# A change to a kernel

A Trainium2 kernel in raw Bass for eight cores. Each change is traced through the code before it is run; then its result is given, and at the end why.

## The inputs

From the reference program:

~~~python
kernel_name = 'mk_decoder_postln_d1_seqx_r8_706d42'
~~~

The reference program's inputs, by name, type and shape, before any split over the cores:

~~~text
x: float32 [4, 256, 256]
ctx_1024: float32 [4, 256, 128]
L0_attn_Wq: float32 [2048, 256]
L0_attn_Wk: float32 [1024, 256]
L0_attn_Wv: float32 [1024, 256]
L0_attn_Wo: float32 [256, 2048]
L0_attn_q_norm_w: float32 [128]
L0_attn_k_norm_w: float32 [128]
L0_xattn_in_proj_w: float32 [256, 128]
L0_xattn_conv_w: float32 [256, 1, 4]
L0_xattn_conv_b: float32 [256]
L0_xattn_x_proj_w: float32 [40, 256]
L0_xattn_dt_proj_w: float32 [256, 8]
L0_xattn_dt_proj_b: float32 [256]
L0_xattn_A_log: float32 [256, 16]
L0_xattn_D: float32 [256]
L0_ffn_c_fc: float32 [256, 1024]
L0_ffn_c_proj: float32 [256, 1024]
~~~

## The kernel

This version passes the check below. Parts that the changes do not touch are left out, as marked.

~~~python
import concourse.bass as bass
from concourse import mybir
from contextlib import ExitStack
B, L, HID = 4, 256, 256
P = 128
CORES = 8
HEADS, KV_HEADS, HD = 16, 8, 128
REP = HEADS // KV_HEADS
CTX = 128
DI, NS, RANK, TAPS = 256, 16, 8, 4
FF = 1024
LT = L // P
HC = HID // P
DC = DI // P
FC = FF // P
GW = (REP + 2) * HD
BC = 2 * NS
STEPS = KV_HEADS
PAD = TAPS - 1
OWN = L // (CORES // B)
SN = NS * DC // STEPS
QUARTERS = NS // SN
CHUNKS = QUARTERS * DC
RMS_EPS, LN_EPS, Q_EPS = 1e-6, 1e-5, 1e-5
SCALE = float(HD) ** -0.5
LEVELS = 255.0
ROUND = 1.5 * 2.0 ** 23
MASKED = -1e30
PART_SCALE = 1024.0
RING = 4
WARM_UP = (30, 44)
FILL = (48, 24, 16, 7, 7, 14, 14, 8, 40)
WHOLE = 1
SPLIT = range(WHOLE, 5)
CHUNKS_AT = [[], [], [0], [1], [2], [3]]
LATE = 6
PARAMS = (("in_projT", DI), ("conv_w", DC * TAPS), ("conv_b", DC), ("x_projT", DC * (BC + RANK)), ("dt_b", DC),
          ("d_skip", DC), ("a_log", DC * NS), ("q_norm", 1), ("k_norm", 1), ("half_flags", 2))
PARAM_WIDTH = sum(w for _, w in PARAMS)
def decoder_layer(nc, x, xT, ctxT, params, dt_projT, w_qkvT, w_oT, c_fc, c_projT, out):
    f32, f32r, bf16, f16 = mybir.dt.float32, mybir.dt.float32r, mybir.dt.bfloat16, mybir.dt.float16
    ALU = mybir.AluOpType
    ACT = mybir.ActivationFunctionType
    AX = mybir.AxisListType
    ctx = ExitStack()
    with ctx:
        def sb(name, shape, dt=f32):
            return ctx.enter_context(nc.sbuf_tensor(name, shape, dt))
        def sem(name):
            return ctx.enter_context(nc.semaphore(name))
# ... lines 51 to 59 left out
        fc_sb, pr_sb = [w_sb[:, r:r + RING // 2].rearrange("p r c n -> p (r c n)").rearrange("p (c n) -> p c n", c=c)
                        for r, c in ((0, HC), (RING // 2, FC))]
# ... lines 62 to 89 left out
        A = sb("A", [P, DC, NS])
# ... lines 91 to 93 left out
        dBu = sb("dBu", [P, 2, SN, L])
# ... lines 95 to 108 left out
        rsinv = sb("rsinv", [P, 2, LT * REP])
        probs = sb("probs", [P, 2, LT, REP, L])
# ... lines 111 to 120 left out
        w1r, w1q = [rounded16[0].bitcast(d).rearrange("p (c n) -> p c n", c=HC) for d in (bf16, f16)]
        w2q = rounded16[1].bitcast(bf16).rearrange("p (c n) -> p c n", c=FC)
# ... lines 123 to 136 left out
        winv = sb("winv", [P, 2])
# ... lines 138 to 145 left out
        PA = ctx.enter_context(nc.psum_tensor("PA", [P, 2, 512], f32))
        PB = ctx.enter_context(nc.psum_tensor("PB", [P, 2, 512], f32))
        PC = ctx.enter_context(nc.psum_tensor("PC", [P, 2, 512], f32))
        mx = PB[:, 1, L:L + LT * REP]
        totals = [PB[:, 1, L + 8:L + 9], PC[:, 1, 0:1]]
        PD = ctx.enter_context(nc.psum_tensor("PD", [P, 2, 512], f32))
        b_dram = nc.dram_tensor("b_scratch", [NS, L], f32, kind="Internal").ap()
        c_dram = nc.dram_tensor("c_scratch", [NS, OWN], f32, kind="Internal").ap()
# ... lines 154 to 190 left out
        dt_ready = sem("dt_ready")
        du_ready = sem("du_ready")
        expA_ready = sem("expA_ready")
        A_ready = sem("A_ready")
        dA_free = sem("dA_free")
        dA_ready = sem("dA_ready")
        dBu_ready = sem("dBu_ready")
        late_dBu_ready = sem("late_dBu_ready")
        prod_ready = sem("prod_ready")
        y_added = sem("y_added")
        y_paired = [sem(f"y{i}_paired") for i in range(DC)]
        y_summed = [sem(f"y{i}_summed") for i in range(DC)]
        y_ready = sem("y_ready")
        proj_done = sem("proj_done")
# ... lines 205 to 215 left out
        qkT_done = sem("qkT_done")
        qT_ready = sem("qT_ready")
        kT_ready = sem("kT_ready")
# ... lines 219 to 222 left out
        rsinv_ready = sem("rsinv_ready")
        normed = sem("normed")
# ... lines 225 to 228 left out
        last_rsinv = sem("last_rsinv")
        last_normed = sem("last_normed")
# ... lines 231 to 238 left out
        abs_summed = sem("abs_summed")
        wscale_ready = sem("wscale_ready")
        winv_ready = sem("winv_ready")
        up_scale_ready = sem("up_scale_ready")
        factor_ready = sem("factor_ready")
        w_scaled = [sem(f"w{k + 1}_scaled") for k in range(2)]
        w_rounded = [sem(f"w{k + 1}_rounded") for k in range(2)]
# ... lines 246 to 276 left out
        def probsT(s, c):
            return PB[:, 0, :] if s + 1 == STEPS and c == 0 else PD[:, c, :]
        def input_of(eng, k):
            q, i = k // DC, k % DC
            eng.wait_ge(bc_loaded[q], 32)
            eng.wait_ge(du_ready, (i + 1) * 2)
            eng.wait_ge(dA_free, k + 1)
            eng.tensor_tensor(dBu[:, k % 2], du[:, i].unsqueeze(1).to_broadcast([P, SN, L]),
                              b_all[:, q * SN:(q + 1) * SN], ALU.mult)\
                .then_inc(late_dBu_ready if k == LATE else dBu_ready, 1)
        def sum_states(eng, i):
            eng.wait_ge(y_added, CHUNKS - DC - (DC - 1 - i))
            half = SN // 2
            eng.tensor_tensor(y_acc[:, i, 0:half], y_acc[:, i, 0:half], y_acc[:, i, half:], ALU.add)\
                .then_inc(y_paired[i], 1)
            eng.wait_ge(y_paired[i], 1)
            eng.tensor_tensor(y_sum[:, i], y_acc[:, i, 0], y_acc[:, i, 1], ALU.add).then_inc(y_summed[i], 1)
        def weights_split(eng, g):
            if g == WHOLE:
                eng.wait_ge(first_split, 2)
            else:
                eng.wait_ge(w_split, g - WHOLE)
        def weights_read(eng, g):
            if g in SPLIT:
                weights_split(eng, g)
            else:
                eng.wait_ge(proj_done, (g + 1) * LT)
        def reach(eng, s, value):
            if value > 0:
                eng.wait_ge(s, value)
        block = ctx.enter_context(nc.Block())
        @block.sync
        def _(sp):
            sp.dma_start(par[:, :], params).then_inc(par_in, 16)
            sp.dma_start(ctx_sb[:, :], ctxT).then_inc(ctx_in, 16)
            sp.dma_start(xT_sb[:, :, :], xT).then_inc(xT_in, 16)
            def load_weights(g):
                if g >= RING:
                    weights_read(sp, g - RING)
                sp.dma_start(w_sb[:, g % RING], w_qkvT[g]).then_inc(w_in[g], 16)
            for g in range(2):
                load_weights(g)
            sp.dma_start(dtw_sb[BC:, :], dt_projT).then_inc(dtw_in, 16)
            for g in range(2, STEPS):
                load_weights(g)
            sp.wait_ge(xdbl_ready, 1)
            sp.dma_start(b_dram, xdbl[0:NS, :]).then_inc(bc_stored, 16)
            sp.dma_start(c_dram, xdbl[NS:BC, L - OWN:]).then_inc(bc_stored, 16)
            sp.wait_ge(bc_stored, 32)
            for q in range(QUARTERS):
                rows = slice(q * SN, (q + 1) * SN)
                sp.dma_start(b_all[:, rows], b_dram[rows].partition_broadcast(P)).then_inc(bc_loaded[q], 16)
                sp.dma_start(c_all[:, rows], c_dram[rows].partition_broadcast(P)).then_inc(bc_loaded[q], 16)
            sp.dma_start(wo_sb[:, :, :], w_oT).then_inc(wo_in, 16)
            sp.dma_start(x_sb[:, :, :], x).then_inc(x_in, 16)
            for k, (w, src, rows) in enumerate(((fc_sb, c_fc, HC // 2), (pr_sb, c_projT, FC // 2))):
                for h in range(2):
                    weights_read(sp, RING + 2 * k + h)
                    sp.dma_start(w[:, h * rows:(h + 1) * rows], src[:, h * rows:(h + 1) * rows])\
                        .then_inc(ffn_in[k][h], 16)
            sp.wait_ge(xn_ready[2], 1)
            sp.dma_start(out, x3[:, 0]).then_inc(stored, 16)
            sp.wait_ge(stored, 16)
        @block.gpsimd
        def _(pool):
            nc.gpsimd.memset(ident[:, :], 0.0).then_inc(zeroed, 1)
            nc.gpsimd.memset(ident16[:, :], 0.0).then_inc(zeroed, 1)
            nc.gpsimd.memset(mask16[:, :], 0.0).then_inc(zeroed, 1)
            for k in range(2):
                nc.gpsimd.memset(dA[:, k, :, 0:1], 0.0).then_inc(dA_free, 1)
            pool.wait_ge(zeroed, 3)
            for m in (ident, ident16):
                nc.gpsimd.affine_select(out=m[:, :], in_=m[:, :], compare_op=ALU.not_equal, fill=1.0, base=0,
                                        pattern=[[-1, P]], channel_multiplier=1).then_inc(const_ready, 1)
            nc.gpsimd.affine_select(out=mask16[:, :], in_=mask16[:, :], compare_op=ALU.is_gt, fill=MASKED, base=0,
                                    pattern=[[1, P]], channel_multiplier=-1).then_inc(const_ready, 1)
            pool.wait_ge(const_ready, 3)
            pool.wait_ge(par_in, 16)
            for t in range(LT):
                nc.gpsimd.tensor_scalar(flag_ident[:, t], ident16[:, :], flags[:, t:t + 1], 1.0, ALU.mult, ALU.mult)\
                    .then_inc(flag_ready, 1)
            def split_weights(g):
                pool.wait_ge(w_in[g], 16)
                if g >= WHOLE + 2:
                    pool.wait_ge(proj_done, (g - 1) * LT)
                nc.gpsimd.tensor_scalar(w_parts[0][:, g % 2], w_sb[:, g % RING], 1.0, 1.0, ALU.mult, ALU.mult)\
                    .then_inc(w_high, 1)
                pool.wait_ge(w_high, g - WHOLE)
                nc.gpsimd.tensor_tensor(w_parts[1][:, g % 2], w_sb[:, g % RING], w_parts[0][:, g % 2].bitcast(f32),
                                        ALU.subtract).then_inc(w_split, 1)
            for g in range(WHOLE + 1, 4):
                split_weights(g)
            def normalize(s):
                pool.wait_ge(rsinv_ready, s + 1)
                for t in range(LT):
                    for j in range(REP):
                        last = nc.gpsimd.tensor_scalar(probs[:, s % 2, t, j], probs[:, s % 2, t, j],
                                                       rsinv[:, s % 2, t * REP + j:t * REP + j + 1], 1.0,
                                                       ALU.mult, ALU.mult)
                last.then_inc(normed, 1)
            def add_y(k):
                if k >= DC:
                    pool.wait_ge(prod_ready, k + 1)
                    reach(pool, y_added, k - 2 * DC + 1)
                    nc.gpsimd.tensor_tensor(y_acc[:, k % DC], y_acc[:, k % DC], prod[:, k % 2], ALU.add)\
                        .then_inc(y_added, 1)
            for s in range(STEPS - 2):
                for k in CHUNKS_AT[s - 1] if s >= 1 else []:
                    add_y(k)
                normalize(s)
                if s + 4 in SPLIT:
                    split_weights(s + 4)
            add_y(3)
            input_of(pool, LATE)
            for k in range(4, CHUNKS):
                add_y(k)
            sum_states(pool, 1)
        @block.scalar
        def _(act):
            nc.scalar.preload_act_table_set("natural_log_exp_and_others")
            def take_qkv(s):
                reach(act, pv_done, s - 2)
                act.wait_ge(proj_done, s * LT + 1)
                nc.scalar.activation(qkv[:, s % 3, 0], PA[:, 0, :], ACT.Copy).then_inc(qkv_ready[0], 1)
            def squares(s, t):
                act.wait_ge(qkv_ready[t], s + 1)
                for j in range(REP + 1):
                    r = t * (REP + 1) + j
                    last = nc.scalar.activation(square[:, t, j], qkv[:, s % 3, t, j * HD:(j + 1) * HD], ACT.Square,
                                                accum_out=ssq[:, s % 2, r:r + 1])
                last.then_inc(ssq_ready, 1)
            def inverse_norms(s):
                act.wait_ge(eps_ready, 2)
                act.wait_ge(ssq_ready, (s + 1) * LT)
                nc.scalar.activation(lnr[:, s % 2], ssq[:, s % 2], ACT.Ln, scale=1.0 / HD, bias=eps_rms[:, :])\
                    .then_inc(ln_ready, 1)
                act.wait_ge(ln_ready, s + 1)
                nc.scalar.activation(rinv[:, s % 2], lnr[:, s % 2], ACT.Exp, scale=-0.5).then_inc(rinv_ready, 1)
            def norm(s):
                take_qkv(s)
                for t in range(LT):
                    squares(s, t)
                inverse_norms(s)
            def take_qT(s):
                act.wait_ge(qkT_done, s + 1)
                nc.scalar.activation(qT[:, :], PB[:, 0, :], ACT.Copy).then_inc(qT_ready, 1)
            def take_last_kT():
                act.wait_ge(wqk_ready, 1)
                act.wait_ge(qkT_done, STEPS)
                nc.scalar.activation(kT[:, :], PB[:, 1, 0:L], ACT.Copy, scale=wqk[:, 0:1]).then_inc(kT_ready, 1)
            def normalize(s):
                act.wait_ge(rsinv_ready, s + 1)
                for k in range(LT * REP):
                    p = probs[:, s % 2, k // REP, k % REP]
                    last = nc.scalar.activation(p, p, ACT.Copy, scale=rsinv[:, s % 2, k:k + 1])
                last.then_inc(normed, 1)
            def normalize_last():
                for t in range(LT):
                    act.wait_ge(last_rsinv, t + 1)
                    for j in range(REP):
                        k = t * REP + j
                        p = probs[:, (STEPS - 1) % 2, t, j]
                        nc.scalar.activation(p, p, ACT.Copy, scale=rsinv[:, (STEPS - 1) % 2, k:k + 1])\
                            .then_inc(last_normed, 1)
            def take_late_attn():
                s = STEPS - 2
                first = s * REP
                act.wait_ge(pv_done, s + 1)
                nc.scalar.activation(attnT[:, first:first + REP], PD[:, 0, :].rearrange("p (j l) -> p j l", j=REP),
                                     ACT.Copy).then_inc(attn_ready, 1)
            def take_pT(s, halves_of=(0,)):
                act.wait_ge(pT_done, s + 1)
                for c in halves_of:
                    nc.scalar.activation(pT[:, c], probsT(s, c), ACT.Copy).then_inc((pT_half0, pT_half1)[c], 1)
            def exponentials(s):
                if s + 1 < STEPS:
                    act.wait_ge(nbias_ready, s + 1)
                reach(act, pT_done, s - 1)
                for t in range(LT):
                    if s + 1 == STEPS:
                        act.wait_ge(last_nbias, t + 1)
                    for j in range(REP):
                        k = t * REP + j
                        r = t * (REP + 1) + j
                        last = nc.scalar.activation(probs[:, s % 2, t, j], PC[:, t, j * L:(j + 1) * L], ACT.Exp,
                                                    bias=nbias[:, s % 2, k:k + 1], scale=rinv[:, s % 2, r:r + 1],
                                                    accum_out=rowsum[:, s % 2, k:k + 1])
                    if s + 1 == STEPS:
                        last.then_inc(last_exp, 1)
                if s + 1 < STEPS:
                    last.then_inc(exp_done, 1)
            def decay(k, states=range(SN)):
                q, i = k // DC, k % DC
                act.wait_ge(dt_ready, i + 1)
                act.wait_ge(A_ready, 1)
                act.wait_ge(dA_free, k + 1)
                for n in states:
                    last = nc.scalar.activation(dA[:, k % 2, n, 1:], dt[:, i, 1:], ACT.Exp,
                                                scale=A[:, i, q * SN + n:q * SN + n + 1])
                if states[-1] + 1 == SN:
                    last.then_inc(dA_ready, 1)
            def sum_magnitudes(k, h):
                act.wait_ge(ffn_in[k][h], 16)
                w, q, rows = ((fc_sb, w1q, HC // 2), (pr_sb, w2q, FC // 2))[k]
                half = slice(h * rows, (h + 1) * rows)
                nc.scalar.activation(q[:, half], w[:, half], ACT.Abs, accum_out=asum[:, k, h:h + 1])\
                    .then_inc(abs_ready, 1)
            def scale_weights(k):
                w = (fc_sb, pr_sb)[k]
                act.wait_ge(winv_ready, k + 1)
                nc.scalar.activation(w, w, ACT.Copy, bias=ROUND, scale=winv[:, k:k + 1]).then_inc(w_scaled[k], 1)
            act.wait_ge(xT_in, 16)
            nc.scalar.activation(xT_parts[0][:, :, :], xT_sb[:, :, :], ACT.Copy).then_inc(x_split, 1)
            act.wait_ge(par_in, 16)
            act.wait_ge(in_done, 1)
            for k in range(TAPS):
                bias = cb_sb[:, 1:2] if k == 0 else 0.0
                nc.scalar.activation(taps[:, k], PC[:, 1, k:k + L], ACT.Identity, bias=bias,
                                     scale=cw_sb[:, 1, k:k + 1]).then_inc(tap_ready, 1)
            act.wait_ge(w_in[WHOLE], 16)
            nc.scalar.activation(w_parts[0][:, WHOLE % 2], w_sb[:, WHOLE], ACT.Copy).then_inc(first_split, 1)
            take_qkv(0)
            def silu_magnitude(i):
                act.wait_ge((tap_added, half_conv)[i], (TAPS, TAPS - 1)[i])
                nc.scalar.activation(sig[:, i], conv[:, i], ACT.Abs).then_inc(silu_abs, 1)
            def scale_k(s):
                act.wait_ge(rinv_ready, s + 1)
                for t in range(LT):
                    r = t * (REP + 1) + REP
                    k = qkv[:, s, t, REP * HD:(REP + 1) * HD]
                    last = nc.scalar.activation(k, k, ACT.Copy, scale=rinv[:, s, r:r + 1])
                last.then_inc(k_norm_ready, 1)
# ... lines 509 to 515 left out
            for i in range(DC):
                act.wait_ge(silu_abs, i + 1)
                nc.scalar.activation(sig[:, i], sig[:, i], ACT.Exp, scale=-1.0).then_inc(silu_exp, 1)
            take_qT(0)
            for i in range(DC):
                act.wait_ge(silu_exp, i + 1)
                nc.scalar.activation(sig[:, i], sig[:, i], ACT.Ln, bias=1.0).then_inc(silu_ln, 1)
            nc.scalar.activation(expA[:, :], alog_sb, ACT.Exp).then_inc(expA_ready, 1)
            squares(1, 0)
# ... lines 525 to 533 left out
            for i in range(DC):
                steps = PD[:, 1, i * L:(i + 1) * L]
                nc.scalar.activation(sp_n[:, i], steps, ACT.Abs, bias=dtb_sb[:, i:i + 1]).then_inc(sp_abs, 1)
                nc.scalar.activation(dt[:, i], steps, ACT.Relu, bias=dtb_sb[:, i:i + 1]).then_inc(sp_relu, 1)
            squares(2, 0)
            squares(2, 1)
            inverse_norms(2)
            act.wait_ge(sp_abs, DC)
            nc.scalar.activation(sp_e, sp_n, ACT.Exp, scale=-1.0).then_inc(sp_exp, 1)
            for s in range(1, STEPS - 1):
                if s > 1:
# ... lines 545 to 550 left out
                if s == 1:
                    act.wait_ge(sp_exp, 1)
                    nc.scalar.activation(sp_l, sp_e, ACT.Ln, bias=1.0).then_inc(sp_ln, 1)
                exponentials(s)
                take_qT(s + 1)
                if s == 2:
                    decay(0, range(SN // 2, SN))
                if 3 <= s < STEPS - 3:
                    for k in CHUNKS_AT[s + 1]:
                        decay(k)
                if s == STEPS - 4:
                    sum_magnitudes(0, 0)
                    sum_magnitudes(0, 1)
                if s == STEPS - 3:
                    decay(4)
                    decay(5)
                    sum_magnitudes(1, 0)
            take_last_kT()
            sum_magnitudes(1, 1)
            normalize(STEPS - 2)
            exponentials(STEPS - 1)
            take_pT(STEPS - 2)
            normalize_last()
            scale_weights(0)
            take_late_attn()
            decay(LATE)
            take_pT(STEPS - 1, range(2))
            decay(LATE + 1)
            for j in range(REP):
                act.wait_ge(last_pv, j + 1)
                nc.scalar.activation(attnT[:, HEADS - REP + j], PD[:, j, 0:L], ACT.Copy)\
                    .then_inc(last_attn, 1)
            def round_weights(k):
                act.wait_ge(w_scaled[k], 1)
                nc.scalar.activation((w1r, w2q)[k], (fc_sb, pr_sb)[k], ACT.Copy, bias=-ROUND)\
                    .then_inc(w_rounded[k], 1)
            round_weights(0)
            scale_weights(1)
            def rstd_of(k, tiles):
                act.wait_ge(mv_ready[k], tiles)
                nc.scalar.activation(lnv[:, k, 0:tiles], mv[:, k, 0:tiles, 1], ACT.Ln, bias=eps_ln[:, :])\
                    .then_inc(lnv_ready[k], 1)
                act.wait_ge(lnv_ready[k], 1)
                nc.scalar.activation(rstd[:, k, 0:tiles], lnv[:, k, 0:tiles], ACT.Exp, scale=-0.5)\
                    .then_inc(rstd_ready[k], 1)
            rstd_of(0, LT)
            act.wait_ge(rstd_ready[0], 1)
            nc.scalar.activation(gate_scale[:, :], rstd[:, 0], ACT.Copy, scale=-1.0).then_inc(gate_scale_ready, 1)
            for t in range(LT):
                nc.scalar.activation(gate_bias[:, t:t + 1], mv[:, 0, t, 0:1], ACT.Copy, scale=rstd[:, 0, t:t + 1])\
                    .then_inc(gate_scale_ready, 1)
            act.wait_ge(gate_scale_ready, LT + 1)
            for t in range(LT):
                nc.scalar.activation(gate[:, t], PA[:, t, 0:OWN], ACT.Exp, scale=gate_scale[:, t:t + 1],
                                     bias=gate_bias[:, t:t + 1]).then_inc(gate_exp, 1)
            act.wait_ge(gate_exp, LT)
            nc.scalar.activation(gate, gate, ACT.Ln, bias=1.0).then_inc(gate_ln, 1)
            act.wait_ge(gate_ln, 1)
            nc.scalar.activation(gate, gate, ACT.Exp, scale=-1.0).then_inc(gate_ready, 1)
            round_weights(1)
            rstd_of(1, 1)
            act.wait_ge(x2T_done, 1)
            nc.scalar.activation(parts[:, 0], PB[:, 1, 0:HID].rearrange("p (c n) -> p c n", c=HC), ACT.Copy,
                                 scale=PART_SCALE).then_inc(part1_ready, 1)
            act.wait_ge(factor_ready, 1)
            for h in range(2):
# ... lines 617 to 624 left out
            nc.scalar.activation(act_qT[:, 0:FC // 2].rearrange("p c n -> p (c n)"),
                                 PA[:, 1, :].bitcast(bf16)[:, 0:FF // 2], ACT.Copy).then_inc(act_qT_ready[0], 1)
            rstd_of(2, 1)
        @block.vector
        def _(dve):
# ... lines 630 to 633 left out
            def take_qkv(s):
                reach(dve, pv_done, s - 2)
                dve.wait_ge(proj_done, (s + 1) * LT)
                nc.vector.tensor_copy(qkv[:, s % 3, 1], PA[:, 1, :]).then_inc(qkv_ready[1], 1)
# ... lines 638 to 644 left out
            for k in range(TAPS):
# ... lines 646 to 649 left out
                else:
                    dve.wait_ge(tap_added, k)
                    nc.vector.scalar_tensor_tensor(conv[:, 0], src, cw_sb[:, 0, k:k + 1], conv[:, 0],
                                                   ALU.mult, ALU.add).then_inc(tap_added, 1)
            dve.wait_ge(first_split, 1)
            nc.vector.tensor_tensor(w_parts[1][:, WHOLE % 2], w_sb[:, WHOLE], w_parts[0][:, WHOLE % 2].bitcast(f32),
# ... lines 656 to 662 left out
            def take_k(s):
                dve.wait_ge(rinv_ready, s + 1)
                for t in range(LT):
                    r = t * (REP + 1) + REP
                    k = qkv[:, s % 3, t, REP * HD:(REP + 1) * HD]
                    last = nc.vector.tensor_scalar(k, k, rinv[:, s % 2, r:r + 1], None, ALU.mult)
                last.then_inc(k_norm_ready, 1)
            def take_kT(s):
                dve.wait_ge(qkT_done, s + 1)
                dve.wait_ge(wqk_ready, 1)
                nc.vector.tensor_scalar(kT[:, :], PB[:, 1, 0:L], wqk[:, 0:1], None, ALU.mult).then_inc(kT_ready, 1)
            def row_max(s):
                if s + 1 == STEPS:
                    for t in range(LT):
                        rows = slice(t * REP, (t + 1) * REP)
                        dve.wait_ge(last_scores, t + 1)
                        nc.vector.tensor_reduce(mx[:, rows], PC[:, t, :].rearrange("p (j k) -> p j k", j=REP), AX.X,
                                                ALU.max).then_inc(last_max, 1)
                        dve.wait_ge(last_max, t + 1)
                        nc.vector.scalar_tensor_tensor(nbias[:, s % 2, rows], mx[:, rows], -1.0,
                                                       rinv[:, s % 2, t * (REP + 1):t * (REP + 1) + REP],
                                                       ALU.mult, ALU.mult).then_inc(last_nbias, 1)
                    return
                dve.wait_ge(scores_done, s + 1)
                nc.vector.tensor_reduce(mx, PC[:, :, :].rearrange("p t (j k) -> p (t j) k", j=REP), AX.X,
                                        ALU.max).then_inc(mx_ready, 1)
                dve.wait_ge(mx_ready, s + 1)
                nc.vector.scalar_tensor_tensor(
                    nbias[:, s % 2].rearrange("p (t j) -> p t j", t=LT), mx.rearrange("p (t j) -> p t j", t=LT),
                    -1.0, rinv[:, s % 2].rearrange("p (t j) -> p t j", t=LT)[:, :, 0:REP], ALU.mult, ALU.mult)\
                    .then_inc(nbias_ready, 1)
            def take_pT(s):
                dve.wait_ge(pT_done, s + 1)
                nc.vector.tensor_copy(pT[:, 1], probsT(s, 1)).then_inc(pT_half1, 1)
            def take_attn(s):
                dve.wait_ge(pv_done, s + 1)
                attended = PD[:, 0, :].rearrange("p (j l) -> p j l", j=REP)
                nc.vector.tensor_copy(attnT[:, s * REP:(s + 1) * REP], attended).then_inc(attn_ready, 1)
            def scan(k):
                reach(dve, prod_ready, k)
                if k == LATE:
                    dve.wait_ge(late_dBu_ready, 1)
                else:
                    dve.wait_ge(dBu_ready, min(k + 1, CHUNKS - 1))
                dve.wait_ge(dA_ready, k + 1)
                nc.vector.tensor_tensor_scan(st[:, :, :].rearrange("p n l -> p (n l)"),
                                             dA[:, k % 2].rearrange("p n l -> p (n l)"),
                                             dBu[:, k % 2].rearrange("p n l -> p (n l)"), 0.0, ALU.mult, ALU.add)\
                    .then_inc(dA_free, 1)
            def output_of(k):
                q, i = k // DC, k % DC
                dve.wait_ge(dA_free, k + 3)
                reach(dve, y_added, k - DC - 1)
                dst = y_acc[:, i] if k < DC else prod[:, k % 2]
                nc.vector.tensor_tensor(dst, st[:, :, L - OWN:], c_all[:, q * SN:(q + 1) * SN], ALU.mult)\
                    .then_inc(prod_ready, 1)
            def silu_exponent():
                for i in range(DC):
                    dve.wait_ge(silu_ln, i + 1)
                    nc.vector.scalar_tensor_tensor(sig[:, i], conv[:, i], 0.0, sig[:, i], ALU.min, ALU.subtract)\
                        .then_inc(silu_log, 1)
            def silu():
                for i in range(DC):
                    dve.wait_ge(sig_ready, i + 1)
                    nc.vector.tensor_tensor(u[:, i], conv[:, i], sig[:, i], ALU.mult).then_inc(u_ready, 1)
            def take_xdbl():
                dve.wait_ge(xdbl_done, 1)
                nc.vector.tensor_copy(xdbl[:, :], PD[0:BC + RANK, 0, 0:L]).then_inc(xdbl_ready, 1)
            def softplus_lost():
                dve.wait_ge(sp_exp, 1)
                nc.vector.tensor_scalar(sp_w, sp_e, 1.0, -1.0, ALU.add, ALU.add).then_inc(sp_w1, 1)
                dve.wait_ge(sp_w1, 1)
                nc.vector.tensor_tensor(sp_n, sp_e, sp_w, ALU.subtract).then_inc(sp_lost, 1)
                dve.wait_ge(sp_lost, 1)
                dve.wait_ge(sp_relu, DC)
                nc.vector.tensor_tensor(dt[:, :, :], dt[:, :, :], sp_n, ALU.add).then_inc(sp_rest, 1)
            def softplus_log():
                dve.wait_ge(sp_ln, 1)
                nc.vector.scalar_tensor_tensor(sp_l, sp_w, 0.0, sp_l, ALU.is_gt, ALU.mult)\
                    .then_inc(sp_gate, 1)
            def softplus_sum():
                dve.wait_ge(sp_rest, 1)
                dve.wait_ge(sp_gate, 1)
                for i in range(DC):
                    nc.vector.tensor_tensor(dt[:, i], dt[:, i], sp_l[:, i], ALU.add).then_inc(dt_ready, 1)
            def dt_times_u():
                for i in range(DC):
                    dve.wait_ge(dt_ready, i + 1)
                    nc.vector.scalar_tensor_tensor(du[:, i, 0:L - OWN], dt[:, i, 0:L - OWN], flags[:, 0:1],
                                                   u[:, i, 0:L - OWN], ALU.mult, ALU.mult).then_inc(du_ready, 1)
                    nc.vector.tensor_tensor(du[:, i, L - OWN:], dt[:, i, L - OWN:], u[:, i, L - OWN:], ALU.mult)\
                        .then_inc(du_ready, 1)
            def magnitude_of(k):
                dve.wait_ge(abs_summed, k + 1)
                nc.vector.tensor_scalar(wscale[:, k:k + 1], totals[k], 1.0 / (HID * FF), Q_EPS,
                                        ALU.mult, ALU.max).then_inc(wscale_ready, 1)
                dve.wait_ge(wscale_ready, k + 1)
                nc.vector.reciprocal(winv[:, k:k + 1], wscale[:, k:k + 1]).then_inc(winv_ready, 1)
                if k == 0:
                    nc.vector.tensor_scalar(up_scale[:, :], wscale[:, 0:1], 1.0 / PART_SCALE, None, ALU.mult)\
                        .then_inc(up_scale_ready, 1)
                    dve.wait_ge(up_scale_ready, 1)
                    nc.vector.tensor_scalar(up_root[:, :], up_scale[:, :], LEVELS ** 0.5, None, ALU.mult)\
                        .then_inc(factor_ready, 1)
                else:
                    nc.vector.tensor_scalar(down_c[:, :], wscale[:, 1:2], 1.0 / LEVELS, None, ALU.mult)\
                        .then_inc(factor_ready, 1)
            def clip_weights(k):
                r, q = ((w1r, w1q), (w2q, w2q))[k]
                dve.wait_ge(w_rounded[k], 1)
                nc.vector.tensor_scalar(q, r, -1.0, 1.0, ALU.max, ALU.min).then_inc(ternary_ready, 1)
            take_qkv(1)
            take_kT(0)
# ... lines 776 to 780 left out
            def invert_sums(s):
                dve.wait_ge(exp_done, s + 1)
                nc.vector.reciprocal(rsinv[:, s % 2], rowsum[:, s % 2]).then_inc(rsinv_ready, 1)
            def invert_last_sums(t):
                s, rows = STEPS - 1, slice(t * REP, (t + 1) * REP)
                dve.wait_ge(last_exp, t + 1)
                nc.vector.reciprocal(rsinv[:, s % 2, rows], rowsum[:, s % 2, rows]).then_inc(last_rsinv, 1)
            for s in range(STEPS - 2):
                if s == 1 or s >= 4:
                    take_qkv(s + 1)
                row_max(s)
                if s > 0:
                    take_k(s + 1)
                if s == 0:
                    take_xdbl()
                else:
                    take_pT(s - 1)
                if s == 1:
                    softplus_lost()
                if s == 2:
                    dt_times_u()
                if s >= 2:
                    input_of(dve, CHUNKS_AT[s][0])
                take_kT(s + 1)
                if s == STEPS - 3:
                    magnitude_of(0)
                if s == 0:
                    nc.vector.tensor_copy(qT[:, :], PB[:, 0, :]).then_inc(qT_ready, 1)
                if s > 2:
                    scan(CHUNKS_AT[s][0])
                invert_sums(s)
                if s >= 1:
                    take_attn(s - 1)
                if s == 1:
                    softplus_log()
                    take_qkv(s + 2)
                    softplus_sum()
                if s == 2:
                    take_qkv(s + 2)
                    scan(CHUNKS_AT[s][0])
                if s >= 2:
                    output_of(CHUNKS_AT[s][0])
            take_qkv(STEPS - 1)
            row_max(STEPS - 2)
            take_k(STEPS - 1)
            take_pT(STEPS - 3)
            input_of(dve, 4)
            scan(4)
            invert_sums(STEPS - 2)
            take_attn(STEPS - 3)
            row_max(STEPS - 1)
            output_of(4)
            invert_last_sums(0)
            take_pT(STEPS - 2)
            invert_last_sums(1)
            input_of(dve, 5)
            scan(5)
            input_of(dve, LATE + 1)
            output_of(5)
            scan(LATE)
            magnitude_of(1)
            output_of(LATE)
            scan(LATE + 1)
            output_of(LATE + 1)
            def state_output(i):
                dve.wait_ge(y_summed[i], 1)
                nc.vector.scalar_tensor_tensor(y[:, i], u[:, i, L - OWN:], d_sb[:, i:i + 1], y_sum[:, i],
                                               ALU.mult, ALU.add).then_inc(y_ready, 1)
            def moments(k, t, src):
                nc.vector.bn_stats(stats[:, k, t], src[:, t]).then_inc(stats_ready[k], 1)
                dve.wait_ge(stats_ready[k], t + 1)
                nc.vector.bn_aggr(mv[:, k, t], stats[:, k, t]).then_inc(mv_ready[k], 1)
            def apply(k, t, src, dst, columns):
                return nc.vector.tensor_scalar(dst[:, t, columns], src[:, t, columns], mv[:, k, t, 0:1],
                                               rstd[:, k, t:t + 1], ALU.subtract, ALU.mult)
# ... lines 856 to 896 left out
            nc.vector.tensor_scalar(act_sq[:, halves[0]], act_sq[:, halves[0]], xinv[:, 0:1], ROUND,
                                    ALU.mult, ALU.add).then_inc(rounded[0], 1)
            for h in range(2):
                dve.wait_ge(rounded[h], 1)
# ... lines 901 to 917 left out
        def _(pe):
            def keep_warm(times):
                for _ in range(times):
                    nc.tensor.matmul(PD[:, 1, 0:P], warm[:, :], warm[:, :], start=True, stop=True)
# ... lines 922 to 937 left out
            def total_magnitude(k):
                pe.wait_ge(ones_ready, 1)
                pe.wait_ge(abs_ready, 2 * (k + 1))
                for h in range(2):
                    last = nc.tensor.matmul(totals[k], ones[:, :], asum[:, k, h:h + 1], start=(h == 0), stop=(h == 1))
                last.then_inc(abs_summed, 1)
            def transpose_qk(s):
                for t in range(LT):
                    pe.wait_ge(qkv_ready[t], s + 1)
                pe.wait_ge(k_norm_ready, s + 1)
                reach(pe, nbias_ready, s)
                if s == STEPS - 2:
                    total_magnitude(0)
                for j in range(REP + 1):
                    dst = PB[:, 0, j * L:(j + 1) * L] if j < REP else PB[:, 1, 0:L]
                    for t in range(LT):
                        last = nc.tensor.transpose(dst[:, t * P:(t + 1) * P], qkv[:, s % 3, t, j * HD:(j + 1) * HD],
                                                   ident[:, :])
# ... lines 956 to 970 left out
            def transpose_probs(s):
                if s + 1 < STEPS:
                    pe.wait_ge(normed, s + 1)
                else:
                    pe.wait_ge(last_normed, LT * REP)
                if s + 1 < STEPS:
                    reach(pe, attn_ready, s)
                for c in range(LT):
                    if s == 0 and c == 1:
                        pe.wait_ge(sp_abs, DC)
                        pe.wait_ge(sp_relu, DC)
                    for j in range(REP):
                        for t in range(LT):
                            last = nc.tensor.transpose(probsT(s, c)[:, j * L + t * P:j * L + (t + 1) * P],
                                                       probs[:, s % 2, t, j, c * P:(c + 1) * P], ident[:, :])
                last.then_inc(pT_done, 1)
            def attend(s):
                pe.wait_ge(pT_half0, s + 1)
                pe.wait_ge(pT_half1, s + 1)
                if s + 1 == STEPS:
                    pe.wait_ge(attn_ready, s)
                    for j in range(REP):
                        for c in range(LT):
                            last = nc.tensor.matmul(PD[:, j, 0:L], qkv[:, s % 3, c, (REP + 1) * HD:],
                                                    pT[:, c, j * L:(j + 1) * L], start=(c == 0), stop=(c == LT - 1))
                        last.then_inc(last_pv, 1)
                    return
                for c in range(LT):
                    last = nc.tensor.matmul(PD[:, 0, :], qkv[:, s % 3, c, (REP + 1) * HD:], pT[:, c],
                                            start=(c == 0), stop=(c == LT - 1))
                last.then_inc(pv_done, 1)
            def out_project(first, end):
                if first == 0:
                    pe.wait_ge(wo_in, 16)
                    pe.wait_ge(x_in, 16)
                    for t in range(LT):
                        pe.wait_ge(qkv_ready[t], STEPS)
                        nc.tensor.matmul(PA[:, t, 0:HID], ident[:, :], x_sb[:, t], start=True, stop=False)
                pe.wait_ge(attn_ready, min((end - 1) // REP + 1, STEPS - 1))
                for h in range(first, end):
                    if h >= HEADS - REP:
                        pe.wait_ge(last_attn, h - (HEADS - REP) + 1)
                    for t in range(LT):
                        tokens = slice(t * P, (t + 1) * P)
                        last = nc.tensor.matmul(PA[:, t, 0:HID], attnT[:, h, tokens], wo_sb[:, h], start=False,
                                                stop=(h == HEADS - 1))
                        if h + 1 == HEADS:
                            last.then_inc(wo_done, 1)
            def low_rank():
                for i in range(DC):
                    pe.wait_ge(u_ready, i + 1)
                    last = nc.tensor.matmul(PD[0:BC + RANK, 0, 0:L], xp_sb[:, i], u[:, i],
                                            start=(i == 0), stop=(i == DC - 1))
                last.then_inc(xdbl_done, 1)
            def time_steps():
                pe.wait_ge(xdbl_ready, 1)
                pe.wait_ge(dtw_in, 16)
                for i in range(DC):
                    last = nc.tensor.matmul(PD[:, 1, i * L:(i + 1) * L], dtw_sb[BC:, i * P:(i + 1) * P], xdbl[BC:, :],
                                            start=True, stop=True)
                last.then_inc(dt_done, 1)
# ... lines 1032 to 1075 left out
            out_project(4, 6)
            transpose_probs(STEPS - 2)
            out_project(6, 8)
            attend(STEPS - 2)
            out_project(8, 12)
            transpose_probs(STEPS - 1)
            total_magnitude(1)
            out_project(12, 14)
            attend(STEPS - 1)
            out_project(14, HEADS)
            keep_warm(FILL[0])
            pe.wait_ge(mv_ready[0], LT)
            keep_warm(FILL[1])
            pe.wait_ge(y_ready, DC)
# ... lines 1090 to 1130 left out
def kernel(**inputs):
# ... lines 1132 to 1135 left out
    def by_chunk(m):
        return m.reshape(m.shape[0] // P, P, *m.shape[1:]).swapaxes(0, 1)
    def roll(m, half, axis):
        return np.roll(m, -half * OWN, axis=axis)
# ... lines 1140 to 1147 left out
    for half in range(CORES // B):
# ... lines 1149 to 1160 left out
        columns["half_flags"] = np.tile(np.array([[half, 1 - half]], f32), (P, 1))
# ... lines 1162 to 1170 left out
    for core in range(CORES):
# ... lines 1172 to 1174 left out
        before = max(0, -start)
# ... lines 1176 to 1181 left out
    args = [nc.dram_tensor(f"in_{k}", maps[0][f"in_{k}"].shape, mybir.dt.from_np(maps[0][f"in_{k}"].dtype),
                           kind="ExternalInput").ap() for k in order]
    args.append(nc.dram_tensor("layer_out", (OWN, HID), mybir.dt.float32, kind="ExternalOutput").ap())
# ... lines 1185 to 1187 left out
    for core in range(CORES):
# ... lines 1189 to 1192 left out
~~~

## The check

Each version is built for the chip and then run in the instruction-level simulator with its race detector on. The run must end, and the outputs must be finite and agree with the reference within bounds. A version can fail by a data race, a semaphore race, a deadlock, NaN or inf, wrong values, a read of memory that it has not written, or a refusal by the build. The simulator fills memory that was never written with NaN and refuses most reads of bytes that still belong to an earlier tile.

## Change 1, to the kernel above

~~~diff
--- before.py
+++ after.py
@@ -32,7 +32,7 @@
 FILL = (48, 24, 16, 7, 7, 14, 14, 8, 40)
 WHOLE = 1
 SPLIT = range(WHOLE, 5)
-CHUNKS_AT = [[], [], [0], [1], [2], [3]]
+CHUNKS_AT = [[], [], [0], [1], [2], [3], [4]]
 LATE = 6
 PARAMS = (("in_projT", DI), ("conv_w", DC * TAPS), ("conv_b", DC), ("x_projT", DC * (BC + RANK)), ("dt_b", DC),
           ("d_skip", DC), ("a_log", DC * NS), ("q_norm", 1), ("k_norm", 1), ("half_flags", 2))
@@ -194,8 +194,7 @@
         A_ready = sem("A_ready")
         dA_free = sem("dA_free")
         dA_ready = sem("dA_ready")
-        dBu_ready = sem("dBu_ready")
-        late_dBu_ready = sem("late_dBu_ready")
+        dBu_ready = [sem(f"dBu{b}_ready") for b in range(2)]
         prod_ready = sem("prod_ready")
         y_added = sem("y_added")
         y_paired = [sem(f"y{i}_paired") for i in range(DC)]
@@ -283,7 +282,7 @@
             eng.wait_ge(dA_free, k + 1)
             eng.tensor_tensor(dBu[:, k % 2], du[:, i].unsqueeze(1).to_broadcast([P, SN, L]),
                               b_all[:, q * SN:(q + 1) * SN], ALU.mult)\
-                .then_inc(late_dBu_ready if k == LATE else dBu_ready, 1)
+                .then_inc(dBu_ready[k % 2], 1)
         def sum_states(eng, i):
             eng.wait_ge(y_added, CHUNKS - DC - (DC - 1 - i))
             half = SN // 2
@@ -380,16 +379,34 @@
                     reach(pool, y_added, k - 2 * DC + 1)
                     nc.gpsimd.tensor_tensor(y_acc[:, k % DC], y_acc[:, k % DC], prod[:, k % 2], ALU.add)\
                         .then_inc(y_added, 1)
-            for s in range(STEPS - 2):
-                for k in CHUNKS_AT[s - 1] if s >= 1 else []:
-                    add_y(k)
+            def normalize_last():
+                for t in range(LT):
+                    pool.wait_ge(last_rsinv, t + 1)
+                    for j in range(REP):
+                        k = t * REP + j
+                        p = probs[:, (STEPS - 1) % 2, t, j]
+                        nc.gpsimd.tensor_scalar(p, p, rsinv[:, (STEPS - 1) % 2, k:k + 1], 1.0, ALU.mult, ALU.mult)\
+                            .then_inc(last_normed, 1)
+            def round_up_weights():
+                pool.wait_ge(winv_ready, 1)
+                nc.gpsimd.tensor_scalar(fc_sb, fc_sb, winv[:, 0:1], ROUND, ALU.mult, ALU.add).then_inc(w_scaled[0], 1)
+                pool.wait_ge(w_scaled[0], 1)
+                nc.gpsimd.tensor_scalar(w1r, fc_sb, 1.0, -ROUND, ALU.mult, ALU.add).then_inc(w_rounded[0], 1)
+            for s in range(STEPS - 1):
                 normalize(s)
                 if s + 4 in SPLIT:
                     split_weights(s + 4)
-            add_y(3)
+                for k in CHUNKS_AT[s]:
+                    input_of(pool, k + 1)
+                    if s + 2 < STEPS:
+                        add_y(k)
+            normalize_last()
             input_of(pool, LATE)
-            for k in range(4, CHUNKS):
-                add_y(k)
+            add_y(4)
+            add_y(5)
+            round_up_weights()
+            add_y(LATE)
+            add_y(LATE + 1)
             sum_states(pool, 1)
         @block.scalar
         def _(act):
@@ -424,20 +441,6 @@
                 act.wait_ge(wqk_ready, 1)
                 act.wait_ge(qkT_done, STEPS)
                 nc.scalar.activation(kT[:, :], PB[:, 1, 0:L], ACT.Copy, scale=wqk[:, 0:1]).then_inc(kT_ready, 1)
-            def normalize(s):
-                act.wait_ge(rsinv_ready, s + 1)
-                for k in range(LT * REP):
-                    p = probs[:, s % 2, k // REP, k % REP]
-                    last = nc.scalar.activation(p, p, ACT.Copy, scale=rsinv[:, s % 2, k:k + 1])
-                last.then_inc(normed, 1)
-            def normalize_last():
-                for t in range(LT):
-                    act.wait_ge(last_rsinv, t + 1)
-                    for j in range(REP):
-                        k = t * REP + j
-                        p = probs[:, (STEPS - 1) % 2, t, j]
-                        nc.scalar.activation(p, p, ACT.Copy, scale=rsinv[:, (STEPS - 1) % 2, k:k + 1])\
-                            .then_inc(last_normed, 1)
             def take_late_attn():
                 s = STEPS - 2
                 first = s * REP
@@ -481,10 +484,12 @@
                 half = slice(h * rows, (h + 1) * rows)
                 nc.scalar.activation(q[:, half], w[:, half], ACT.Abs, accum_out=asum[:, k, h:h + 1])\
                     .then_inc(abs_ready, 1)
-            def scale_weights(k):
-                w = (fc_sb, pr_sb)[k]
-                act.wait_ge(winv_ready, k + 1)
-                nc.scalar.activation(w, w, ACT.Copy, bias=ROUND, scale=winv[:, k:k + 1]).then_inc(w_scaled[k], 1)
+            def scale_down_weights():
+                act.wait_ge(winv_ready, 2)
+                nc.scalar.activation(pr_sb, pr_sb, ACT.Copy, bias=ROUND, scale=winv[:, 1:2]).then_inc(w_scaled[1], 1)
+            def round_down_weights():
+                act.wait_ge(w_scaled[1], 1)
+                nc.scalar.activation(w2q, pr_sb, ACT.Copy, bias=-ROUND).then_inc(w_rounded[1], 1)
             act.wait_ge(xT_in, 16)
             nc.scalar.activation(xT_parts[0][:, :, :], xT_sb[:, :, :], ACT.Copy).then_inc(x_split, 1)
             act.wait_ge(par_in, 16)
@@ -560,32 +565,24 @@
                         decay(k)
                 if s == STEPS - 4:
                     sum_magnitudes(0, 0)
-                    sum_magnitudes(0, 1)
                 if s == STEPS - 3:
                     decay(4)
-                    decay(5)
-                    sum_magnitudes(1, 0)
+                    sum_magnitudes(0, 1)
             take_last_kT()
+            decay(5)
+            exponentials(STEPS - 1)
+            take_pT(STEPS - 2, range(2))
+            decay(LATE)
+            sum_magnitudes(1, 0)
+            take_late_attn()
+            decay(LATE + 1)
             sum_magnitudes(1, 1)
-            normalize(STEPS - 2)
-            exponentials(STEPS - 1)
-            take_pT(STEPS - 2)
-            normalize_last()
-            scale_weights(0)
-            take_late_attn()
-            decay(LATE)
             take_pT(STEPS - 1, range(2))
-            decay(LATE + 1)
             for j in range(REP):
                 act.wait_ge(last_pv, j + 1)
                 nc.scalar.activation(attnT[:, HEADS - REP + j], PD[:, j, 0:L], ACT.Copy)\
                     .then_inc(last_attn, 1)
-            def round_weights(k):
-                act.wait_ge(w_scaled[k], 1)
-                nc.scalar.activation((w1r, w2q)[k], (fc_sb, pr_sb)[k], ACT.Copy, bias=-ROUND)\
-                    .then_inc(w_rounded[k], 1)
-            round_weights(0)
-            scale_weights(1)
+            scale_down_weights()
             def rstd_of(k, tiles):
                 act.wait_ge(mv_ready[k], tiles)
                 nc.scalar.activation(lnv[:, k, 0:tiles], mv[:, k, 0:tiles, 1], ACT.Ln, bias=eps_ln[:, :])\
@@ -607,7 +604,7 @@
             nc.scalar.activation(gate, gate, ACT.Ln, bias=1.0).then_inc(gate_ln, 1)
             act.wait_ge(gate_ln, 1)
             nc.scalar.activation(gate, gate, ACT.Exp, scale=-1.0).then_inc(gate_ready, 1)
-            round_weights(1)
+            round_down_weights()
             rstd_of(1, 1)
             act.wait_ge(x2T_done, 1)
             nc.scalar.activation(parts[:, 0], PB[:, 1, 0:HID].rearrange("p (c n) -> p c n", c=HC), ACT.Copy,
@@ -700,10 +697,7 @@
                 nc.vector.tensor_copy(attnT[:, s * REP:(s + 1) * REP], attended).then_inc(attn_ready, 1)
             def scan(k):
                 reach(dve, prod_ready, k)
-                if k == LATE:
-                    dve.wait_ge(late_dBu_ready, 1)
-                else:
-                    dve.wait_ge(dBu_ready, min(k + 1, CHUNKS - 1))
+                dve.wait_ge(dBu_ready[k % 2], k // 2 + 1)
                 dve.wait_ge(dA_ready, k + 1)
                 nc.vector.tensor_tensor_scan(st[:, :, :].rearrange("p n l -> p (n l)"),
                                              dA[:, k % 2].rearrange("p n l -> p (n l)"),
@@ -791,6 +785,8 @@
                 row_max(s)
                 if s > 0:
                     take_k(s + 1)
+                if s == 3:
+                    output_of(0)
                 if s == 0:
                     take_xdbl()
                 else:
@@ -799,15 +795,13 @@
                     softplus_lost()
                 if s == 2:
                     dt_times_u()
-                if s >= 2:
-                    input_of(dve, CHUNKS_AT[s][0])
+                if s == 2:
+                    input_of(dve, 0)
+                if s > 2:
+                    scan(CHUNKS_AT[s][0])
                 take_kT(s + 1)
-                if s == STEPS - 3:
-                    magnitude_of(0)
                 if s == 0:
                     nc.vector.tensor_copy(qT[:, :], PB[:, 0, :]).then_inc(qT_ready, 1)
-                if s > 2:
-                    scan(CHUNKS_AT[s][0])
                 invert_sums(s)
                 if s >= 1:
                     take_attn(s - 1)
@@ -818,30 +812,28 @@
                 if s == 2:
                     take_qkv(s + 2)
                     scan(CHUNKS_AT[s][0])
-                if s >= 2:
+                if s > 2:
                     output_of(CHUNKS_AT[s][0])
             take_qkv(STEPS - 1)
             row_max(STEPS - 2)
             take_k(STEPS - 1)
             take_pT(STEPS - 3)
-            input_of(dve, 4)
             scan(4)
             invert_sums(STEPS - 2)
             take_attn(STEPS - 3)
+            magnitude_of(0)
             row_max(STEPS - 1)
             output_of(4)
             invert_last_sums(0)
-            take_pT(STEPS - 2)
             invert_last_sums(1)
-            input_of(dve, 5)
             scan(5)
             input_of(dve, LATE + 1)
             output_of(5)
             scan(LATE)
-            magnitude_of(1)
             output_of(LATE)
             scan(LATE + 1)
             output_of(LATE + 1)
+            magnitude_of(1)
             def state_output(i):
                 dve.wait_ge(y_summed[i], 1)
                 nc.vector.scalar_tensor_tensor(y[:, i], u[:, i, L - OWN:], d_sb[:, i:i + 1], y_sum[:, i],
@@ -946,7 +938,7 @@
                     pe.wait_ge(qkv_ready[t], s + 1)
                 pe.wait_ge(k_norm_ready, s + 1)
                 reach(pe, nbias_ready, s)
-                if s == STEPS - 2:
+                if s == STEPS - 1:
                     total_magnitude(0)
                 for j in range(REP + 1):
                     dst = PB[:, 0, j * L:(j + 1) * L] if j < REP else PB[:, 1, 0:L]
@@ -1079,8 +1071,8 @@
             attend(STEPS - 2)
             out_project(8, 12)
             transpose_probs(STEPS - 1)
+            out_project(12, 14)
             total_magnitude(1)
-            out_project(12, 14)
             attend(STEPS - 1)
             out_project(14, HEADS)
             keep_warm(FILL[0])
~~~

### Trace

1. The diff, in order.
 - `CHUNKS_AT` gains `[4]` at index 6.
 - `dBu_ready` becomes a pair indexed by `k % 2`; `late_dBu_ready` goes.
 - Pool gains `normalize_last` (`probs[:, 1]`, `last_normed`) and `round_up_weights` (`fc_sb`, `w1r`, `w_scaled[0]`, `w_rounded[0]`). Its loop runs s = 0..6 and makes inputs 1 to 5.
 - Act loses both normalizations and the up-weight rounding; `take_pT(STEPS - 2)` takes both halves; decays and `sum_magnitudes` move.
 - Vector makes inputs 0 and 7 only, scans before `take_kT`, defers `output_of(0)` to s = 3, and moves both `magnitude_of` calls.
 - PE moves `total_magnitude(0)` into `transpose_qk(7)` and `total_magnitude(1)` behind `out_project(12, 14)`.

2. Indices. Pool's `range(STEPS - 1)` gives s = 0..6, and the list has 7 entries. Inputs by pool: s=2 gives 1, s=3 gives 2, s=4 gives 3, s=5 gives 4, s=6 gives 5, then 6. Vector makes 0 and 7. Every chunk is made once. `s + 2 < STEPS` admits `add_y` for k = 0..3, of which 0 and 1 do nothing; 4 to 7 follow. `sum_states(pool, 1)` waits for y_added 6, which are chunks 2..7.

3. Can a `dBu_ready` wait be met by the wrong increment? Buffer 0 takes chunks 0 (vector), 2, 4, 6 (pool); `scan(k)` waits `k // 2 + 1`. Input 2 waits `dA_free` 3: two memsets plus scan 0. Buffer 1 takes 1, 3, 5 (pool) and 7 (vector). Input 7 waits `dA_free` 8, so scan 5 is over, and scan 5 waited for count 3. Each increment is behind the preceding wait, and the same waits protect the buffer bytes.

4. `output_of` reads `c_all` with no wait of its own. Vector formerly waited on `bc_loaded[q]` inside its own inputs. For chunk 2, pool's `input_of` waits `bc_loaded[1]` at 32 (both loads), then increments `dBu_ready[0]`, and `scan(2)` waits for 2. Chunk 4 goes the same way through q = 2; chunk 6 follows vector's own `input_of(7)`. The order passes through pool.

5. Deadlock, middle trip s = 4. Vector: `row_max(4)`, `take_k(5)`, `take_pT(3)`, `scan(2)`, needing input 2 (pool at s=3, after `normalize(3)`, whose `invert_sums(3)` is past) and `dA_ready` 3 (`decay(2)`, act at s=3, needing scan 0). Then `take_kT(5)`, `invert_sums(4)`, `take_attn(3)`, `output_of(2)`. Pool: `normalize(4)`, input 3 (`dA_free` 4 from scan 1), `add_y(2)` on prod_ready 3. No return edge. `decay(1)` lies in lines left out, so scan 1's supplier is not judged.

6. Deadlock, end. Scan 4 needs input 4 (pool s=5, ahead of `add_y(3)`) and `decay(4)`. Act: `decay(5)` on scan 3, `exponentials(7)`, `take_pT(6)`, `decay(6)` on scan 4, `take_late_attn` on `pv_done` 7, `decay(7)` on scan 5, then `sum_magnitudes(1, 1)`. PE reaches `total_magnitude(1)` after `out_project(12, 14)`, which needs attn_ready 7 from `take_late_attn`; abs_ready 4 then comes from act, which is not waiting on PE there. Vector's `output_of(6)` needs y_added 3: pool's `add_y(4)` needs only prod_ready 5, after `normalize_last`. `output_of(7)` needs y_added 4, before `round_up_weights`. The chain runs through.

7. Shared counters. `normed` and `last_normed` now have pool as sole incrementer. `pT_half1` takes six increments from vector, then act's. Act's seventh waits `pT_done` 7, and `transpose_probs(6)` waits attn_ready 6, which follows vector's `take_pT(5)`. Ordered.

8. Operands of the new pool work. `fc_sb`, `winv`, `rsinv`, `probs` and `w1r` are SBUF; the Trainium skill bars GpSimd only from PSUM. Both stages of the rounding are separated by a `w_scaled[0]` wait. The magnitude pass reads `fc_sb` and writes `w1q` scratch before `winv_ready` can rise. The clip waits on `w_rounded[0]`. Multiply then add of ROUND keeps the integer rounding but for near-ties.

9. `totals[1]` is `PC[:, 1, 0:1]`. PE writes it after `transpose_probs(7)`, which waits `last_normed` 4, hence after the last exponentials read PC. Vector reads it ahead of its state outputs. Nothing printed collides.

10. `totals[0]` is `PB[:, 1, 264]`: bank 1 of PB, shared with `dst = ... PB[:, 1, 0:L]`, the k transpose, and with `mx`. Before the change, PE wrote the total in `transpose_qk(6)`, and vector read it after its own `take_kT(6)`, thus after qkT_done 7; the next PE write to that bank waits for nbias_ready 7, later on vector. Both sides were closed, and ACT had no part in it.

11. Now the total is made in `transpose_qk(7)`, directly before the transposes. `reach(pe, nbias_ready, 7)` orders it after `row_max(6)`, so `mx` is safe. Vector's `magnitude_of(0)` waits `abs_summed` 1 and reads PB bank 1. There is no `take_kT(7)` on vector: the last k transpose is read by act, `nc.scalar.activation(kT[:, :], PB[:, 1, 0:L], ...)`, behind `qkT_done` 8. Does anything order vector's read against PE's transpose or act's read?

12. Against PE: vector's preceding waits are `exp_done` 7 and `pv_done` 6. Whether `attend(5)` stands behind `transpose_qk(7)` is in the PE lines left out; if it does, PE is closed. Against act: `take_last_kT` increments `kT_ready`, which reaches vector only through scores and `last_scores` in `row_max(7)`, after `magnitude_of(0)`. In the other direction, `winv_ready` is awaited by pool, and act only much later at 2. So no printed line orders the two reads. They cover partitions 0..127 of the same bank, on two engines; the Trainium skill's page on PSUM counts ScalarE read against VectorE read on one bank and quadrant as a collision.

13. Weighing. Counters, chunk buffers, deadlock and operands close. What remains is PB bank 1: act's k copy beside vector's read of the total, unordered on the printed lines, with the PE transpose possibly a third party. Whether the detector marks a pair of reads is the doubt, so a pass stays possible. The forecast is a PSUM bank conflict around `magnitude_of(0)`.

Verdict before the run: it fails with a data race (chance of passing: 39 in 100).

### Result

The version failed with a data race.

~~~text
PsumBankConflict: PSUM bank conflict (core 0): DVE READ(PB) and the earlier Activation READ(PB) both use PSUM bank 3, partitions 0-31, and nothing orders them: the earlier instruction is Activation instruction #161 and engine DVE is only synchronized with Activation instructions through #159.
Prior Instruction I-497 : ACT Activation wait:S[qkT_done]>=8 out=[dt.float32@kT_set:[[256, 128], [1, 256]]] in=[dt.float32@PB_set+512:[[1024, 128], [1, 256]], 0, dt.float32@wqk_set:[[1, 128], [1, 1]], 0] func=ActivationFunctionType.Copy  update:S[kT_ready]++1
Current Instruction I-799 : DVE TensorScalarPtr wait:S[abs_summed]>=1 out=[dt.float32@wscale_set:[[2, 128], [1, 1]]] in=[dt.float32@PB_set+776:[[1024, 128], [1, 1]], 0.000003814697265625, 0.00001] op0=AluOpType.mult reverse0=False op1=AluOpType.max reverse1=False apply_transpose=False is_tensor_scalar_addr=False is_scalar_tensor_tensor=False is_tensor_tensor_scan=False negate_second_output=False  update:S[wscale_ready]++1
~~~

## Trying a fix

Step 12 found it. Activation #161 (I-497, qkT_done 8) is the last k copy; DVE's I-799 (abs_summed 1) is magnitude_of(0), reading PB_set+776, column 264 of the same bank 3. DVE knows Activation only through #159; awaiting kT_ready 8 supplies the missing order.

~~~diff
--- before.py
+++ after.py
@@ -822,4 +822,5 @@
             invert_sums(STEPS - 2)
             take_attn(STEPS - 3)
+            dve.wait_ge(kT_ready, STEPS)
             magnitude_of(0)
             row_max(STEPS - 1)
~~~

kT_ready gains seven counts from vector and the eighth from act's copy, which itself follows qkT_done 8, so both PE's transposes and act's read precede the total's read. Act's copy needs only row_max(6), take_k(7) and take_qkv(7) from vector, all earlier, so no cycle is seen. totals[1] follows the last exponentials. The remaining risk is a second conflict hidden behind this one, perhaps in left-out lines; passing is likelier. Chance of passing: 77 in 100.

The patched version passed the check.

The run confirms that `dve.wait_ge(kT_ready, STEPS)` cures the conflict; the patched version was not run on a chip. Vector's read of the total can no longer overlap the last k transposes and act's copy. The forecast's "needs only `row_max(6)`, `take_k(7)` and `take_qkv(7)`" is false: act also passes `decay(4)`, which waits for `dA_free` 5 and so for `scan(2)`. That too comes earlier on vector, so no cycle follows.

## Why change 1 failed

Two engines that touch one PSUM bank in the same 32-partition quadrant need an order between them, two reads included. The message applies that rule, and the Trainium skill's page on PSUM counts ScalarE read with VectorE read. In the passing kernel vector read the total before `row_max(6)`; PE's last transposes wait for nbias_ready 7, and act for `qkT_done` 8, so both came after it. On a chip an overlap can return wrong data and end with status 1004, so harm is possible; the version was not run on one.

The trace in hindsight. Steps 10 to 12 decided it: the total moved beside act's k copy, and "no printed line orders the two reads".

Step 6, "needs only prod_ready 5": `add_y(4)` also does `reach(pool, y_added, 1)`, met by pool's own `add_y(2)`.

Step 13's doubt, whether a pair of reads is marked, is settled: it is. PE against vector rested on left-out lines and the message does not settle it; the patched version orders it through `kT_ready`. Step 5's `decay(1)` supplier also rested on left-out lines. Step 8's "near-ties" was a guess.

To carry over. When a change moves a small PSUM result or its reader, list every engine that touches the same bank and quadrant around the new place, reads included, and find the wait or chain of waits that orders each pair of accesses from different engines.
